# A change to a kernel

A Trainium2 kernel in Tile. Each change is traced through the code before it is run; then its result is given, and at the end why.

## The inputs

From the reference program:

~~~python
kernel_name = 'mk_metaformer_d2_conv_nhwc128_524ca1'
~~~

The reference program's inputs, by name, type and shape:

~~~text
x: float32 [4, 64, 64, 128]
L0_conv_w_qkv: float32 [128, 384]
L0_conv_w_out: float32 [128, 128]
L0_conv_b_out: float32 [128]
L0_ffn_W: float32 [128, 128]
L0_ffn_V: float32 [128, 128]
L0_ffn_gamma: float32 [128]
L0_ffn_beta: float32 [128]
L1_conv_in_proj_w: float32 [512, 128]
L1_conv_conv_w: float32 [256, 1, 3, 3]
L1_conv_conv_b: float32 [256]
L1_conv_x_proj_w: float32 [4, 40, 256]
L1_conv_dt_proj_w: float32 [4, 256, 8]
L1_conv_dt_proj_b: float32 [4, 256]
L1_conv_A_logs: float32 [1024, 16]
L1_conv_Ds: float32 [1024]
L1_conv_norm_g: float32 [256]
L1_conv_norm_b: float32 [256]
L1_conv_out_proj_w: float32 [128, 256]
L1_ffn_gate_w: float32 [64, 128]
L1_ffn_gate_b: float32 [64]
L1_ffn_weight1: float32 [64, 129, 512]
L1_ffn_weight2: float32 [64, 513, 128]
~~~

## The kernel

This version passes the check below. Parts that the changes do not touch are left out, as marked.

~~~python
from contextlib import ExitStack
import concourse.bass as bass
import concourse.tile as tile
from concourse import mybir
from concourse._compat import with_exitstack
from concourse.masks import make_identity
F32 = mybir.dt.float32
AF = mybir.ActivationFunctionType
ALU = mybir.AluOpType
AX = mybir.AxisListType
PSUM = bass.MemoryType.PSUM
DRAM = bass.MemoryType.DRAM
P = 128
B, HW, C = 4, 64, 128
L = HW * HW
CH = 512
NCH = L // CH
RPC = CH // HW
HEADS, DH = 4, 32
D, N, R, K = 256, 16, 8, 4
ND = D // P
NB, BLOCK = 4, 125
DT_ROWS = 0, 96
LP = -(-L // BLOCK) * BLOCK
# ... lines 25 to 29 left out
MOST = 20.0
# ... lines 31 to 40 left out
    mean = ps.tile([P, CH], F32, tag="mm", name="ln_mean")
# ... lines 42 to 48 left out
    var = ps.tile([P, CH], F32, tag="mm", name="ln_var")
# ... lines 50 to 52 left out
    nc.scalar.activation(sd, var, AF.Sqrt, bias=eps)
# ... lines 54 to 56 left out
class Norms:
    def __init__(self, nc, cst, ident, channels, banks=4):
# ... lines 59 to 61 left out
        self.row = cst.tile([P, NCH // 4, P], F32, name="norm_row")
        for a in range(NCH // 4):
            nc.vector.memset(self.mean_at[:, a, a : a + 1], 1.0 / channels)
            for g in range(4):
                rows = slice(32 * g, 32 * g + 32)
                at = 32 * g + a
# ... lines 68 to 71 left out
        return ps.tile([P, CH], F32, tag="norm", name="norm_var", bufs=bufs)
# ... lines 73 to 76 left out
            mean = ps.tile([P, CH], F32, tag="mm", name="norm_mean_ps", bufs=self.banks)
# ... lines 78 to 91 left out
    def end(self, work, var, eps):
        r = work.tile([P, CH], F32, tag="norm_r", name="norm_r")
        self.nc.scalar.activation(r, var, AF.Sqrt, bias=eps)
        self.nc.vector.reciprocal(r, r)
        return r
    def scale(self, ps, r, a, centred):
        nc = self.nc
        step = 4 if self.banks > 3 else 2
        for first in range(0, 4, step):
# ... lines 101 to 103 left out
                each[g] = ps.tile([P, CH], F32, tag="mm", name="norm_each", bufs=self.banks)
# ... lines 105 to 108 left out
def constant(nc, pool, value, name, shape=(P, 1)):
# ... lines 110 to 126 left out
def attention_of_small(ctx, tc, a, x1, flag):
    nc = tc.nc
    cst = ctx.enter_context(tc.tile_pool(name="at_c", bufs=1))
    NJ = L // P
    RING = 8
# ... lines 132 to 134 left out
    ident = cst.tile([P, P], F32, name="ident")
# ... lines 136 to 147 left out
    largest = cst.tile([P, 3, B], F32, name="largest")
# ... lines 149 to 160 left out
    def prepare(b, ln_b, r, big, work, ps):
# ... lines 162 to 164 left out
        sums = work.tile([P, 2, NCH], F32, tag="sums", name="sums")
# ... lines 166 to 181 left out
        norm = work.tile([P, 4, 2], F32, tag="norm", name="norm")
# ... lines 183 to 198 left out
    def attend(stream, work, ps):
        ring = work.tile([P, RING * HEADS, CH], F32, tag="ring", name="ring", bufs=1)
# ... lines 201 to 204 left out
        def scores(tag, size):
# ... lines 206 to 226 left out
            at = 0
# ... lines 228 to 302 left out
        def halves(limit):
            n = 0
            while n < limit and state["halves"] > 0 and ready:
                half = state["half"]
                if n and half == 0 and ready[0][1] == 0:
                    break
                tile = ready[0]
                weighted(half, *tile)
                whole = tile[1] == 0
                if half or whole:
                    ready.pop(0)
                state["half"] = 0 if whole else 1 - half
                state["halves"] -= 4 if whole else 2
                n += 2 if whole else 1
            return n
# ... lines 318 to 320 left out
        turn = 0
# ... lines 322 to 361 left out
    ):
# ... lines 363 to 371 left out
        bound = cst.tile([P, 1], F32, name="bound")
# ... lines 373 to 401 left out
def attention_of_any(ctx, tc, a, x1):
    nc = tc.nc
    cst = ctx.enter_context(tc.tile_pool(name="at_c", bufs=1))
    big = ctx.enter_context(tc.tile_pool(name="at_b", bufs=2))
    work = ctx.enter_context(tc.tile_pool(name="at_w", bufs=2))
    dram = ctx.enter_context(tc.tile_pool(name="at_d", bufs=2, space=DRAM))
    ps = ctx.enter_context(tc.tile_pool(name="at_p", bufs=2, space=PSUM))
    ident = cst.tile([P, P], F32, name="ident")
# ... lines 410 to 417 left out
    NJ = L // P
# ... lines 419 to 425 left out
    def heads(b, p, ln):
# ... lines 427 to 431 left out
        ):
            t = big.tile([P, L], F32, tag=name, name=f"{name}_{b}_{p}")
            sums = work.tile([P, NCH], F32, tag="sums", name="sums")
            for c in range(NCH):
                pt = ps.tile([P, CH], F32, tag="mm", name="qk_ps")
# ... lines 437 to 442 left out
            norm = work.tile([P, 4], F32, tag="norm", name="norm")
# ... lines 444 to 457 left out
            pt = ps.tile([P, 8, 2, DH], F32, tag="mm", name="v_ps")
# ... lines 459 to 468 left out
    def attend(b, p, x, q, k, v):
        part = work.tile([P, 2, NJ, NCH], F32, tag="part", name="part", bufs=1)
# ... lines 471 to 483 left out
        nc.vector.tensor_reduce(top, part, AX.X, ALU.max, negate=True)
        for i in range(2):
            pt = ps.tile([P, CH], F32, tag="mm", name="top_ps")
# ... lines 487 to 530 left out
            pt = ps.tile([P, CH], F32, tag="mm", name="o_ps")
# ... lines 532 to 555 left out
def rnn(ctx, tc, a, x1, x2):
    nc = tc.nc
    cst = ctx.enter_context(tc.tile_pool(name="rn_c", bufs=1))
    ident = cst.tile([P, P], F32, name="ident")
# ... lines 560 to 570 left out
    work = ctx.enter_context(tc.tile_pool(name="rn_w", bufs=2))
# ... lines 572 to 584 left out
    with tc.tile_pool(name="rn_p", bufs=2, space=PSUM) as ps:
        pt = ps.tile([P, CH], F32, tag="one", name="guess_ps", bufs=1)
# ... lines 587 to 589 left out
        for c in range(NCH):
            for b in range(B):
                nc.scalar.activation(
# ... lines 593 to 595 left out
                    bias=guess,
# ... lines 597 to 621 left out
        most = cst.tile([P, 1], F32, name="most")
        nc.vector.reduce_max(most, moved, axis=AX.X)
        pt = ps.tile([P, CH], F32, tag="one", name="most_ps", bufs=1)
        nc.tensor.matmul(pt[0:1, :P], most, ident, start=True, stop=True)
        far = cst.tile([1, 1], F32, name="far")
# ... lines 627 to 631 left out
def rnn_inputs(ctx, tc, a, x1, ident, eps5, z, stats):
    nc = tc.nc
    cst = ctx.enter_context(tc.tile_pool(name="ri_c", bufs=1))
    work = ctx.enter_context(tc.tile_pool(name="ri_w", bufs=2))
    ps = ctx.enter_context(tc.tile_pool(name="ri_p", bufs=2, space=PSUM))
    norms = Norms(nc, cst, ident, C)
    w_ffn = loaded(nc, cst, a["w_ffn"], "w_ffn")
    def centred(b):
# ... lines 640 to 648 left out
        return ln, norms.end(work, var, eps5)
    ahead = centred(0)
    for b in range(B):
# ... lines 652 to 654 left out
        for c in range(NCH):
            if c % 4 == 0:
                norms.scale(ps, r, c // 4, [[ln[:, chunk(c + g)]] for g in range(4)])
            pt = ps.tile([P, CH], F32, tag="wx", name="wx_ps")
            nc.tensor.matmul(pt, w_ffn, ln[:, chunk(c)], start=True, stop=True)
            nc.scalar.copy(z[:, b, chunk(c)], pt)
            nc.vector.bn_stats(stats[:, b * NCH + c, :], z[:, b, chunk(c)])
def one_by_one(tc, ident, vt, z, y, x1, x2):
# ... lines 663 to 666 left out
    ):
# ... lines 668 to 670 left out
        for c in range(L // steps):
            pt = ps.tile([P, steps, B], F32, tag="step", name="step")
            nc.tensor.matmul(
# ... lines 674 to 678 left out
                skip_group_check=True,
            )
            for s in range(steps):
                t = c * steps + s
                nc.tensor.matmul(
# ... lines 684 to 688 left out
                    skip_group_check=True,
# ... lines 690 to 698 left out
def selective_scan(ctx, tc, a, x2, x3):
# ... lines 700 to 706 left out
    us, ys = stored("u"), stored("y")
# ... lines 708 to 711 left out
    scan_inputs(tc, a, x2, us, gates)
# ... lines 713 to 715 left out
    scans(tc, a, us, ys, flag)
    with tc.If(nc.values_load(flag) > 0):
        scans(tc, a, us, ys, None)
    scan_outputs(tc, a, x2, ys, gates, x3)
@with_exitstack
def scan_inputs(ctx, tc, a, x2, us, gates):
    nc = tc.nc
    cst = ctx.enter_context(tc.tile_pool(name="si_c", bufs=1))
    big = ctx.enter_context(tc.tile_pool(name="si_b", bufs=1))
    work = ctx.enter_context(tc.tile_pool(name="si_w", bufs=2))
    ps = ctx.enter_context(tc.tile_pool(name="si_p", bufs=3, space=PSUM))
    ident = cst.tile([P, P], F32, name="ident")
    make_identity(nc, ident)
    norms = Norms(nc, cst, ident, C, banks=3)
    eps6 = constant(nc, cst, 1e-6, "eps6")
    w_in = loaded(nc, cst, a["w_in"], "w_in")
    w_conv = loaded(nc, cst, a["w_conv"], "w_conv")
    zeros = constant(nc, cst, 0.0, "zeros", (P, LP - L))
# ... lines 734 to 736 left out
    ident32 = cst.tile([P, 32], F32, name="ident32")
    b_conv = cst.tile([P, ND, 4], F32, name="b_conv")
    for i in range(4):
        rows = slice(32 * i, 32 * i + 32)
        nc.vector.tensor_copy(ident32[rows], ident[rows, rows])
        nc.sync.dma_start(b_conv[rows], a["b_conv"].rearrange("(r j) h -> j h r", j=32))
    diag = cst.tile([P, ND, 9, 32], F32, name="diag")
    for h in range(ND):
        for n in range(9):
            nc.vector.tensor_scalar_mul(diag[:, h, n, :], ident32, w_conv[:, h, n : n + 1])
    def centred(b):
        ln = big.tile([P, L], F32, tag="ln", name=f"ln_{b}", bufs=2)
        var = norms.begin(ps, 1)
        for n in range(NCH // 4):
            xs = []
            for c in range(4 * n, 4 * n + 4):
                x = work.tile([P, CH], F32, tag="x", name="x", bufs=6)
                nc.sync.dma_start(x, x2[b][:, chunk(c)])
                xs.append([x])
            yield
            yield
            norms.centre(ps, work, var, n, xs, [[ln[:, chunk(4 * n + g)]] for g in range(4)])
            yield
            yield
        centres[b] = ln, norms.end(work, var, eps6)
    def projected(b):
        ln, r = centres[b]
        xin = xins[b] = big.tile([P, ND, L], F32, tag="xin", name=f"xin_{b}", bufs=2)
        for c in range(NCH):
            if c % 4 == 0:
                norms.scale(ps, r, c // 4, [[ln[:, chunk(c + g)]] for g in range(4)])
            z = work.tile([P, ND, CH], F32, tag="z", name="z")
            for h in range(2 * ND):
                pt = ps.tile([P, CH], F32, tag="mm", name="in_ps")
                nc.tensor.matmul(
                    pt, w_in[:, h * P : (h + 1) * P], ln[:, chunk(c)], start=True, stop=True
# ... lines 773 to 778 left out
            yield
    def convolved(b):
        for h in range(ND):
            u = big.tile([P, L], F32, tag="u", name=f"u_{b}", bufs=2)
            image = xins[b][:, h, :].rearrange("p (h w) -> p h w", w=HW)
            for c0 in range(0, NCH, 4):
                if b == images[-1] and c0:
                    pt = [ps.tile([P, CH], F32, tag="mm", name="conv_ps") for _ in range(3)]
                    pt.append(ps.tile([P, CH], F32, tag="norm", name="conv_ps", bufs=1))
# ... lines 788 to 790 left out
                for n, (dy, dx) in enumerate(taps):
                    left, right = max(0, -dx), min(HW, HW - dx)
                    for i in range(4):
                        first = (c0 + i) * RPC
                        top, end = max(first, -dy), min(first + RPC, HW - dy)
                        for r in range(4):
                            rows = slice(32 * r, 32 * r + 32)
                            to = pt[r][32 * i : 32 * i + 32, :].rearrange("p (h w) -> p h w", w=HW)
                            nc.tensor.matmul(
                                to[:, top - first : end - first, left:right],
                                diag[rows, h, 3 * (dy + 1) + dx + 1, :],
                                image[rows, top + dy : end + dy, left + dx : right + dx],
# ... lines 803 to 805 left out
                for r in range(4):
                    for i in range(4):
                        rows = slice(32 * i, 32 * i + 32)
                        nc.scalar.activation(
# ... lines 810 to 812 left out
                            bias=b_conv[rows, h, r : r + 1],
                        )
                yield
# ... lines 816 to 820 left out
            for o, t in enumerate((u, by_columns)):
                nc.sync.dma_start(us[b][o][:, h, :L], t)
                nc.sync.dma_start(us[b][o][:, h, L:], zeros)
    centres, xins = {}, {}
    images = list(range(B))[::-1]
    for _ in centred(images[0]):
        pass
    for nth in range(-1, B):
        others = [
            step(images[n])
            for step, n in ((projected, nth + 1), (centred, nth + 2))
            if n < B
        ]
        for _ in convolved(images[nth]) if nth >= 0 else range(ND * NCH // 4):
            for _ in range(2):
                for other in others:
                    next(other, None)
        for other in others:
            for _ in other:
                pass
@with_exitstack
def scans(ctx, tc, a, us, ys, flag):
    nc = tc.nc
    cst = ctx.enter_context(tc.tile_pool(name="sc_c", bufs=1))
    work = ctx.enter_context(tc.tile_pool(name="sc_w", bufs=2))
    dram = ctx.enter_context(tc.tile_pool(name="sc_d", bufs=4, space=DRAM))
    ps = ctx.enter_context(tc.tile_pool(name="sc_p", bufs=2, space=PSUM))
    T, W, NS, Q = BLOCK, NB * BLOCK, 4, N // 4
    JB = LP // T
# ... lines 850 to 856 stand in the diff
    C_RING = 8
    SKIP = CH - LANE
# ... lines 859 to 871 stand in the diff
    nc.vector.reduce_sum(one, ident[:, R : R + 1 + DT_ROWS[1] : DT_ROWS[1]], axis=AX.X)
    for h, row in enumerate(DT_ROWS):
        nc.sync.dma_start(w_dt[row : row + R + 1], a["w_dt"][:, :, h * P : (h + 1) * P])
    ds = loaded(nc, cst, a["ds"], "ds")
    na = loaded(nc, cst, a["a_logs"], "a_logs")
    nc.scalar.activation(na, na, AF.Exp)
# ... lines 878 to 886 stand in the diff
    products = cst.tile([P, RINGS[2] * 2 * LANE], F32, name="products")
    slots = {id(ring): n for ring, n in zip((decays, states, products), RINGS)}
    zeros = constant(nc, cst, 0.0, "zeros", (P, P))
    dbs = [ps.tile([P, 2 * CH], F32, tag=f"db{i}", name=f"db{i}", bufs=1) for i in range(2)]
    for db in dbs:
        nc.vector.memset(db[:, SKIP : SKIP + 2 * LANE], 0.0)
        ones = bass.AP(db.tensor, db.offset + SKIP, [db.ap[0], [S, 4 * ND + 1], [1, 1]])
        nc.vector.memset(ones, 1.0)
    if flag is None:
        most = constant(nc, cst, MOST, "most")
# ... lines 897 to 915 stand in the diff
            self.back = k >= 2
            self.blocks = list(range(NB))[:: -1 if self.back else 1]
            begin = JB - 1 if self.back else 0
            self.begins = [i for i in range(NB) if (w * NB + i) % JB == begin]
            self.pieces = []
            for b in range(B):
                first, end = max(w * W, b * LP), min(w * W + W, (b + 1) * LP)
                if first < end:
                    self.pieces.append(
                        (b, slice(first - b * LP, end - b * LP), slice(first - w * W, end - w * W))
                    )
            self.data = slice(0, T) if self.back else slice(2, 2 + T)
            self.into = T + 1 if self.back else 1
            self.at = 1 if self.back else 2
            self.outof = 0 if self.back else T + 1
        def order(self, ap):
            return backwards(ap) if self.back else ap
    STEP = (T - 32) // (NS - 1)
    assert STEP * (NS - 1) + 32 == T <= 32 * NS
    def quartered(of, to, turned):
        for half in range(2) if turned else (None,):
            i = NB if half is None else NB // 2
            yield (
                to if half is None else to[:, :, 2 * half : 2 * half + 2],
                bass.AP(
                    of.tensor,
                    of.offset + (0 if half is None else (2 - 2 * half) * T),
# ... lines 943 to 963 stand in the diff
            xd[64 : 64 + N].rearrange("n (i t) -> n i t", i=NB),
        )
        yield -29
        b_rows = work.tile([32 + N, NS, NB, 32], F32, tag="b_rows", name="b_rows", bufs=1)
# ... lines 968 to 987 stand in the diff
        yield -21
# ... lines 989 to 1009 stand in the diff
        for turn, i in ((-14, 0), (-13, 2)):
            yield turn
            nc.vector.tensor_mul(
                v.b_diag[:, i : i + 2].rearrange("p s n t -> p (s n) t"),
                b_ps[:, i : i + 2]
                .rearrange("p s (n o) -> p (s n) o", o=1)
                .to_broadcast([P, 2 * N, 32]),
                ident32.rearrange("p (o t) -> p o t", o=1).to_broadcast([P, 2 * N, 32]),
            )
            h = i // 2
# ... lines 1020 to 1038 stand in the diff
            self.start = NB * g + g % 2
            self.tiles = []
        def decay(self, n):
            v = self.v
            at = 4 * self.q + n
            scale = na[:, v.k, self.h, at : at + 1]
            to, dt = window_of(decays, slice(0, P), self, n, v.at, v.dt[:, self.h])
            nc.scalar.activation(to, dt, AF.Exp, scale=scale)
    class Tile:
        def __init__(self, p, pair, nth):
            self.p, self.pair, self.nth = p, pair, nth
            self.v, self.q = pair[0].v, pair[0].q
            self.block = self.v.blocks[nth]
            self.c_at = p % C_RING * 4 * T
        def load(self):
            nc.sync.dma_start(
                c_ring[:, self.c_at : self.c_at + 4 * T],
                self.v.c_rows[self.block, 4 * self.q : 4 * self.q + 4, :]
                .rearrange("(o n) t -> o (n t)", o=1)
                .to_broadcast([P, 4 * T]),
# ... lines 1059 to 1065 stand in the diff
                nc.vector.memset(self.edge(self.db[:, SKIP:], v.into), 0.0)
            for s in range(NS):
                for h in range(ND):
                    first = 32 * ((self.block + 2 * h) % 4)
                    rows = slice(first, first + 32)
                    bank = self.db[:, SKIP + h * LANE :][:, :LANE]
                    to = v.at + STEP * s
                    b = v.b_other if h else v.b_diag
                    nc.tensor.matmul(
                        bank.rearrange("p (n t) -> p n t", n=4)[:, :, to : to + 32],
                        v.dtu[rows, h, s, :],
                        b[rows, s, 4 * self.q : 4 * self.q + 4, :],
# ... lines 1078 to 1087 stand in the diff
        def slot(self, ring, shift=0):
            at = slot_of(ring, self) + shift
            return ring[:, at : at + 2 * LANE]
        def scan(self):
            order = self.v.order
            shift = 1 if self.v.back else 0
            nc.vector.tensor_tensor_scan(
                order(self.slot(states)),
                order(self.slot(decays, shift)),
                order(self.db[:, SKIP + shift :][:, : 2 * LANE]),
# ... lines 1098 to 1101 left out
        def carry(self):
            if self.nth < NB - 1:
                later = self.pair[0].tiles[self.nth + 1]
            elif self.pair[0].g + Q < len(pairs):
                later = pairs[self.pair[0].g + Q][0].tiles[0]
            else:
                return
            if later.block in later.v.begins:
                last = zeros[:, : 4 * ND].rearrange("p (h n) -> p h n", h=ND)
            else:
                last = self.edge(self.slot(states), self.v.outof)
            nc.scalar.copy(self.edge(later.slot(decays), later.v.into), last)
        def times_c(self):
            first = c_ring[:, self.c_at :]
            c = bass.AP(
                c_ring.tensor, first.offset, [first.ap[0], [0, ND], [T, 4], [1, T]]
            )
            h, to = (
                self.slot(ring).rearrange("p (l n t) -> p l n t", n=4, t=S)[
                    :, :, :, self.v.data
                ]
# ... lines 1123 to 1162 stand in the diff
            v = Window(k, w)
            todo.append(v)
            for q in range(Q):
                pair = [Group(v, h, q, len(pairs)) for h in range(ND)]
                pairs.append(pair)
                for nth in range(NB):
                    t = Tile(pair[0].start + 2 * nth, pair, nth)
                    at[t.p] = t
                    for g in pair:
                        g.tiles.append(t)
    BEFORE = 40
    with tc.manual_schedule():
        running = []
        def projections(p):
            nth, turn = divmod(p + BEFORE, TILES)
            if turn == 0 and nth < len(todo):
                v = todo[nth]
                v.steps, v.starts = project(v), nth * TILES
                v.goes_on = next(v.steps)
                running.append(v)
            for v in list(running):
                while v.goes_on is not None and p - v.starts >= v.goes_on:
                    v.goes_on = next(v.steps, None)
                if v.goes_on is None:
                    running.remove(v)
        def decay(p):
            for g, which in exponentials.get(p % TILES, ()):
                g += p // TILES * Q
                if g in range(len(pairs)):
                    for n in which:
                        pairs[g][n // 4].decay(n % 4)
# ... lines 1194 to 1201 left out
            13: [(4, (3, 4, 5))],
            14: [(4, (6, 7))],
            15: [(5, (0, 1))],
            0: [(1, (2, 3, 4))],
            1: [(1, (5, 6, 7))],
        }
        def before(p):
            w, turn = divmod(p - 13, TILES)
            if turn or w not in range(len(todo)) or todo[w].k == 3:
                return
# ... lines 1212 to 1226 stand in the diff
                if g in range(len(pairs)):
                    sum_of(pairs[g], n)
            w, turn = divmod(p - 23, TILES)
            if turn == 0 and w in range(len(todo)):
                add_other(todo[w])
        def finished(p):
            w, turn = divmod(p - 25, TILES)
            if turn == 0 and w in range(len(todo)):
                finish(todo[w])
        for p in range(-BEFORE, max(at) + 12):
            finished(p)
            if p + 1 in at:
                at[p + 1].fill()
            if p - 1 in at:
                at[p - 1].carry()
            if p in at:
                at[p].scan()
            sums(p)
            if p in at:
                at[p].times_c()
            if p + 5 in at:
                at[p + 5].load()
            before(p)
            decay(p)
            projections(p)
# ... lines 1252 to 1260 stand in the diff
    nc = tc.nc
    cst = ctx.enter_context(tc.tile_pool(name="so_c", bufs=1))
    work = ctx.enter_context(tc.tile_pool(name="so_w", bufs=2))
    ps = ctx.enter_context(tc.tile_pool(name="so_p", bufs=4, space=PSUM))
    ident = cst.tile([P, P], F32, name="ident")
    make_identity(nc, ident)
    norms = Norms(nc, cst, ident, D)
    eps5 = constant(nc, cst, 1e-5, "eps5")
    norm = loaded(nc, cst, a["norm"], "norm")
    w_out = loaded(nc, cst, a["w_out"], "w_out")
    def centred(b):
        by_columns = work.tile([P, ND, L], F32, tag="yc", name=f"yc_{b}", bufs=1)
        nc.sync.dma_start(by_columns, ys[b][1][:, :, :L])
        other = by_columns.rearrange("p d (w h) -> p d h w", w=HW)
        t = work.tile([P, ND, L], F32, tag="t", name=f"ln_y_{b}")
        var = norms.begin(ps, 2)
        for n in range(NCH // 4):
            yn = []
            for c in range(4 * n, 4 * n + 4):
                y = work.tile([P, ND, CH], F32, tag="y", name="y", bufs=5)
                nc.sync.dma_start(y, ys[b][0][:, :, chunk(c)])
                for h in range(ND):
                    rows = y[:, h].rearrange("p (h w) -> p h w", w=HW)
                    nc.vector.tensor_add(rows, rows, other[:, h, c * RPC : (c + 1) * RPC, :])
                yn.append([y[:, h] for h in range(ND)])
# ... lines 1286 to 1293 left out
        return t, norms.end(work, var, eps5)
    ahead = centred(0)
    for b in range(B):
# ... lines 1297 to 1299 left out
        for c in range(NCH):
            t = ln[:, :, chunk(c)]
            if c % 4 == 0:
                norms.scale(
# ... lines 1304 to 1307 left out
            for h in range(ND):
                nc.scalar.activation(
                    t[:, h, :],
                    t[:, h, :],
                    AF.Identity,
                    scale=norm[:, 0, h : h + 1],
                    bias=norm[:, 1, h : h + 1],
# ... lines 1315 to 1317 left out
            for h in range(ND):
                nc.tensor.matmul(
                    pt, w_out[:, h, :], t[:, h, :], start=h == 0, stop=h == ND - 1
# ... lines 1321 to 1326 left out
def experts(ctx, tc, a, x3, out):
    nc = tc.nc
    cst = ctx.enter_context(tc.tile_pool(name="ex_c", bufs=1))
    big = ctx.enter_context(tc.tile_pool(name="ex_b", bufs=1))
    work = ctx.enter_context(tc.tile_pool(name="ex_w", bufs=2))
    ps = ctx.enter_context(tc.tile_pool(name="ex_p", bufs=4, space=PSUM))
    dram = ctx.enter_context(tc.tile_pool(name="ex_d", bufs=1, space=DRAM))
    ident = cst.tile([P, P], F32, name="ident")
    make_identity(nc, ident)
    norms = Norms(nc, cst, ident, C)
# ... lines 1337 to 1346 left out
    for pair in range(B // 2):
        lns = []
        logits = passing.tile([P, L], F32, tag="logits", name="logits")
        for i in range(2):
            b = 2 * pair + i
            x = big.tile([P, L], F32, tag=f"x{b}", name=f"x_{b}")
            nc.sync.dma_start(x, x3[b])
            xs.append(x)
            ln = passing.tile([P, L], F32, tag=f"ln{i}", name=f"ln_{b}")
            lns.append(ln)
# ... lines 1357 to 1362 left out
            r = norms.end(work, var, eps5)
            rows = slice(E * i, E * i + E)
            for c in range(NCH):
                if c % 4 == 0:
                    norms.scale(ps, r, c // 4, views[c // 2 + 1])
                pt = ps.tile([P, CH], F32, tag="mm", name="gate_ps")
# ... lines 1369 to 1371 left out
        nc.vector.tensor_reduce(t[:, 0:1], logits, AX.X, ALU.max, negate=True)
        nc.scalar.activation(logits, logits, AF.Exp, bias=t[:, 0:1], accum_out=t[:, 1:2])
# ... lines 1374 to 1377 left out
        kept = big.tile([P, L], F32, tag=f"kept{pair}", name=f"kept_{pair}")
        nc.vector.match_replace(kept, top, logits, 0.0)
        nc.vector.tensor_sub(kept, logits, kept)
        chosen.append(kept)
        accs = [ps.tile([P, E], F32, tag="acc", name="pool_ps", bufs=2) for _ in range(2)]
        for g in range(L // CH):
# ... lines 1384 to 1388 left out
            for i in range(2):
                pl = ps.tile([P, 4, P], F32, tag="mm", name="ln_t_ps")
# ... lines 1391 to 1393 left out
                nc.scalar.copy(sl, pl)
# ... lines 1395 to 1403 left out
        for i in range(2):
            nc.vector.tensor_copy(pooled[:, :, 2 * pair + i], accs[i])
    G, AHEAD = 4, 6
# ... lines 1407 to 1422 left out
    outs = cst.tile([P, SETS, C], F32, name="outs")
    hidden = {}
    def first_layer(s):
        pt = ps.tile([P, HID], F32, tag="mm", name="h_ps")
# ... lines 1427 to 1437 left out
    def turned(s, h):
        pt = ps.tile([P, NHC, G, 32], F32, tag="mm", name="h_t_ps")
        for n in range(NHC):
            nc.tensor.transpose(
                pt[:, n].rearrange("p g b -> p (g b)"), h[:, n : HID : NHC], ident
            )
        t = work.tile([P, NHC, G, 32], F32, tag="hidden", name="hidden", bufs=3)
        bias = b1[:, :, G * s : G * s + G].rearrange("p n (g o) -> p n g o", o=1)
        nc.vector.tensor_add(t, pt, bias.to_broadcast([P, NHC, G, 32]))
        nc.scalar.activation(t, t, AF.Gelu)
        hidden[s] = t
    def second_layer(s):
        pt = ps.tile([P, C], F32, tag="mw", name="e_ps", bufs=1)
# ... lines 1451 to 1460 left out
        nc.scalar.copy(outs[:, s, :], pt)
    hs = {}
    for s in range(SETS + 2):
# ... lines 1464 to 1467 left out
        if 0 <= s - 1 < SETS:
            turned(s - 1, hs.pop(s - 1))
        if 0 <= s - 2 < SETS:
            second_layer(s - 2)
    turned_outs = dram.tile([P, SETS, C], F32, name="turned_outs")
    nc.sync.dma_start(turned_outs, outs)
    by_expert = []
    for pair in range(B // 2):
        t = work.tile([P, C], F32, tag="by_expert", name="by_expert")
        for i in range(2):
            for g in range(G):
                row = 32 * g + 2 * pair + i
                nc.sync.dma_start(t[E * i + g : E * i + E : G, :], turned_outs[row])
        nc.vector.tensor_add(t, t, b2)
        by_expert.append(t)
    for pair in range(B // 2):
        for c in range(NCH):
            pos = []
            for i in range(2):
                rows = slice(E * i, E * i + E)
                po = ps.tile([P, CH], F32, tag="mm", name="scatter_ps")
                nc.tensor.matmul(
                    po, by_expert[pair][rows], chosen[pair][rows, chunk(c)], start=True, stop=True
                )
                pos.append(po)
            for i in range(2):
                b = 2 * pair + i
# ... lines 1495 to 1508 left out
def laid_out(i):
    import numpy as np
    def heads_of(w):
        w = w.reshape(C, 2, 2, DH)
        return np.concatenate([w, np.zeros_like(w)], axis=3).reshape(C, 2, P)
    def each_head(w):
        pair = heads_of(w)
        out = np.zeros((C, 2, 2, P), w.dtype)
        out[:, :, 0, : P // 2] = pair[:, :, : P // 2]
        out[:, :, 1, P // 2 :] = pair[:, :, P // 2 :]
        return out
    def apart(w):
        out = np.zeros((K, P, D), w.dtype)
        out[:, 32 : 32 + N], out[:, 64 : 64 + N] = w[:, R : R + N], w[:, R + N :]
# ... lines 1523 to 1530 stand in the diff
    gate_b = i["L1_ffn_gate_b"]
    arrays = {
        "x": i["x"].reshape(B * L, C).T,
        "wq": qkv[:, :C],
        "wk": qkv[:, C : 2 * C],
        "wv": qkv[:, 2 * C :],
        "wo": i["L0_conv_w_out"],
        "wq_each": each_head(qkv[:, :C]),
        "wk_pairs": heads_of(qkv[:, C : 2 * C]),
        "wo_pairs": i["L0_conv_w_out"].reshape(2, 2 * DH, C).transpose(1, 0, 2),
        "bo": i["L0_conv_b_out"].reshape(C, 1),
# ... lines 1542 to 1548 stand in the diff
        "w_dt": np.concatenate(
            [i["L1_conv_dt_proj_w"].transpose(2, 0, 1), i["L1_conv_dt_proj_b"][None]], axis=0
# ... lines 1551 to 1560 stand in the diff
        "w2": w2[:, :HID, :].reshape(E, P, NHC * C).transpose(1, 0, 2),
        "b1": w1[:, C, :].reshape(E, P, NHC).transpose(1, 2, 0),
        "b2": np.concatenate([w2[:, HID, :], w2[:, HID, :]], axis=0),
    }
    return {k: np.ascontiguousarray(v) for k, v in arrays.items()}
def kernel(**inputs):
    import numpy as np
    import concourse.bacc as bacc
    from concourse.bass_utils import run_bass_kernel_spmd
    arrays = laid_out({k: np.asarray(v) for k, v in inputs.items()})
    nc = bacc.Bacc("TRN2", target_bir_lowering=False, num_devices=1)
    a = {
        k: nc.dram_tensor(f"in_{k}", v.shape, F32, kind="ExternalInput").ap()
        for k, v in arrays.items()
    }
    out = nc.dram_tensor("out", (C, B * L), F32, kind="ExternalOutput").ap()
# ... lines 1577 to 1580 left out
    return np.ascontiguousarray(got.T).reshape(B, HW, HW, C)
~~~

## The check

Each version is built for the chip and then run in the instruction-level simulator with its race detector on. The run must end, and the outputs must be finite and agree with the reference within bounds. A version can fail by a data race, a semaphore race, a deadlock, NaN or inf, wrong values, a read of memory that it has not written, or a refusal by the build. The simulator fills memory that was never written with NaN and refuses most reads of bytes that still belong to an earlier tile. Tile gives a tile its slot at its first write; tiles of one tag take their slots in the order in which the code first writes them, while other ready work may be reordered; a deadlock over slots is found when the kernel is built.

## Change 1, to the kernel above

~~~diff
--- before.py
+++ after.py
@@ -850,7 +850,7 @@
     NW = B * JB // NB
     assert NW * NB == B * JB
     TILES = Q * NB
-    HALF = P // 2
+    HALF, WH = P // 2, W // 2
     S = T + 2
     LANE = 4 * S
     RINGS = 12, 4, 12
@@ -859,13 +859,9 @@
     ident = cst.tile([P, P], F32, name="ident")
     make_identity(nc, ident)
     ident32 = cst.tile([P, 32], F32, name="ident32")
-    fold = cst.tile([P, HALF], F32, name="fold")
     for i in range(4):
         rows = slice(32 * i, 32 * i + 32)
         nc.vector.tensor_copy(ident32[rows], ident[rows, rows])
-    for i in range(2):
-        rows = slice(HALF * i, HALF * i + HALF)
-        nc.vector.tensor_copy(fold[rows], ident[rows, rows])
     w_x = loaded(nc, cst, a["w_x"], "w_x")
     w_dt = cst.tile([P, K, P], F32, name="w_dt")
     one = cst.tile([P, 1], F32, name="one")
@@ -878,9 +874,9 @@
     nc.vector.tensor_scalar_mul(na, na, -1.0)
     skip = cst.tile([P, ND], F32, name="skip")
     nc.vector.reduce_sum(skip, ds.rearrange("p k h -> p h k"), axis=AX.X)
-    skips = cst.tile([P, ND, HALF], F32, name="skips")
+    skips = cst.tile([P, ND, 32], F32, name="skips")
     for h in range(ND):
-        nc.vector.tensor_scalar_mul(skips[:, h], fold, skip[:, h : h + 1])
+        nc.vector.tensor_scalar_mul(skips[:, h], ident32, skip[:, h : h + 1])
     decays = cst.tile([P, RINGS[0] * 2 * LANE + 1], F32, name="decays")
     nc.vector.memset(decays, 0.0)
     states = cst.tile([P, RINGS[1] * 2 * LANE], F32, name="states")
@@ -897,19 +893,26 @@
     else:
         largest = cst.tile([P, K * NW], F32, name="largest")
     c_ring = cst.tile([P, C_RING * 4 * T], F32, name="c_ring")
-    mm = ps.tile([P, ND, CH], F32, tag="mm", name="mm", bufs=1)
+    ym = ps.tile([P, 4, CH], F32, tag="ym", name="ym", bufs=1)
+    nc.vector.memset(ym, 0.0)
+    y, mm = ym[:, :, :WH], ym[:, :, CH // 2 :]
+    wide = mm[:, :, :WH]
+    def cleared(of):
+        nc.scalar.copy(of, zeros[:, 0:1].rearrange("p (r o) -> p r o", o=1).to_broadcast(list(of.shape)))
     def slot_of(ring, t):
         n = slots[id(ring)]
         if n % (3 * NB) == 0:
             return (t.pair[0].g % (n // NB) * NB + t.nth) * 2 * LANE
         return t.p % n * 2 * LANE
-    def window_of(ring, rows, g, n, at, other):
-        places = [slot_of(ring, g.tiles[g.v.blocks.index(i)]) + g.h * LANE for i in range(NB)]
+    def window_of(ring, rows, g, n, at, other, blocks=range(NB)):
+        places = [slot_of(ring, g.tiles[g.v.blocks.index(i)]) + g.h * LANE for i in blocks]
         first = ring[rows, places[0] + n * S + at :]
         of = bass.AP(
-            ring.tensor, first.offset, [first.ap[0], [places[1] - places[0], NB], [1, T]]
+            ring.tensor,
+            first.offset,
+            [first.ap[0], [places[1] - places[0], len(places)], [1, T]],
         )
-        return of, other.rearrange("p (i t) -> p i t", i=NB)
+        return of, other.rearrange("p (i t) -> p i t", t=T)
     class Window:
         def __init__(self, k, w):
             self.k = k
@@ -943,21 +946,31 @@
                     [of.ap[0], [STEP, NS], [T, i], [1, 32]],
                 ),
             )
+    def halves(of, h):
+        return of[:, h].rearrange("p (j t) -> p j t", j=2)
     def project(v):
         k = v.k
         yield -BEFORE
         v.u = work.tile([P, ND, W], F32, tag="u", name="u")
         for b, of, to in v.pieces:
             nc.sync.dma_start(v.u[:, :, to], us[b][k % 2][:, :, of])
-        x_ps = mm[:, 0]
         for h, turn in enumerate((-33, -31)):
             yield turn
-            nc.tensor.matmul(
-                x_ps[:, :W], w_x[:, h, k, :], v.u[:, h, :], start=h == 0, stop=h == ND - 1
-            )
+            for j in range(2):
+                nc.tensor.matmul(
+                    wide[:, j],
+                    w_x[:, h, k, :],
+                    v.u[:, h, j * WH : (j + 1) * WH],
+                    start=False,
+                    stop=h == ND - 1,
+                    skip_group_check=True,
+                )
         yield -30
         xd = work.tile([P, W], F32, tag="xd", name="xd", bufs=1)
-        nc.scalar.activation(xd, x_ps[:, :W], AF.Identity, bias=one)
+        nc.scalar.activation(
+            xd.rearrange("p (j t) -> p j t", j=2), wide[:, :2], AF.Identity, bias=one
+        )
+        cleared(wide[:, :2])
         v.c_rows = dram.tile([NB, N, T], F32, tag="c", name="c_rows")
         nc.sync.dma_start(
             v.c_rows.rearrange("i n t -> n i t"),
@@ -968,20 +981,28 @@
         for to, of in quartered(xd[32 : 32 + N], b_rows[32:], False):
             nc.scalar.copy(to, of)
         yield -23
-        pts = mm[:, :, :W]
-        for h, row in enumerate(DT_ROWS):
-            rows = slice(row, row + R + 1)
-            nc.tensor.matmul(pts[:, h], w_dt[rows, k, :], xd[rows], start=True, stop=True)
+        for j in range(2):
+            for h, row in enumerate(DT_ROWS):
+                rows = slice(row, row + R + 1)
+                nc.tensor.matmul(
+                    wide[:, 2 * h + j],
+                    w_dt[rows, k, :],
+                    xd[rows, j * WH : (j + 1) * WH],
+                    start=False,
+                    stop=True,
+                    skip_group_check=True,
+                )
         yield -22
         e = work.tile([P, ND, W], F32, tag="e", name="e", bufs=1)
+        parts = e.rearrange("p h (j t) -> p (h j) t", j=2)
         if v is todo[0]:
             nc.scalar.preload_act_table_set("natural_log_exp_and_others")
         if flag is None:
-            nc.scalar.activation(e, pts, AF.Relu, scale=-1.0, bias=most)
+            nc.scalar.activation(parts, wide, AF.Relu, scale=-1.0, bias=most)
             nc.scalar.activation(e, e, AF.Exp, scale=-1.0, bias=most)
         else:
             nth = todo.index(v)
-            nc.scalar.activation(e, pts, AF.Exp, accum_out=largest[:, nth : nth + 1])
+            nc.scalar.activation(parts, wide, AF.Exp, accum_out=largest[:, nth : nth + 1])
         low = work.tile([P, ND * NS * P], F32, tag="low", name="low", bufs=1)
         bound = low[:, : ND * W].rearrange("p (h t) -> p h t", h=ND)
         nc.scalar.activation(bound, e, AF.Copy, scale=-0.5, bias=1.0)
@@ -989,21 +1010,30 @@
         nc.gpsimd.tensor_mul(bound, bound, e)
         if flag is None:
             for h in range(ND):
-                nc.vector.tensor_max(bound[:, h], pts[:, h], bound[:, h])
-        nc.scalar.activation(pts, e, AF.Ln, bias=1.0)
+                nc.vector.tensor_max(halves(bound, h), wide[:, 2 * h : 2 * h + 2], halves(bound, h))
+        nc.scalar.activation(wide, parts, AF.Ln, bias=1.0)
         yield -19
         v.dt = work.tile([P, ND, W], F32, tag="dt", name="dt")
         for h, turn in enumerate((-19, -18)):
             yield turn
-            nc.vector.tensor_max(v.dt[:, h], pts[:, h], bound[:, h])
+            nc.vector.tensor_max(
+                halves(v.dt, h), wide[:, 2 * h : 2 * h + 2], halves(bound, h)
+            )
         yield -17
         dtu = work.tile([P, ND, W], F32, tag="e", name="dtu", bufs=1)
         nc.gpsimd.tensor_mul(dtu, v.dt, v.u)
         yield -15
-        b_ps = mm[:, 1, : NS * N].rearrange("p (s n) -> p s n", s=NS)
+        b_ps = mm[:, 2, : NS * N].rearrange("p (s n) -> p s n", s=NS)
         for i in range(NS):
             part = b_rows[32 : 32 + N, i].rearrange("n i t -> n (i t)")
-            nc.tensor.transpose(b_ps[:, i, :], part, ident[32 : 32 + N, 32 : 32 + N])
+            nc.tensor.matmul(
+                b_ps[:, i, :],
+                part,
+                ident[32 : 32 + N, 32 : 32 + N],
+                start=False,
+                stop=True,
+                skip_group_check=True,
+            )
         yield -14
         v.b_diag = work.tile([P, NS, N, 32], F32, tag="b_diag", name="b_diag")
         quarters = work.tile([P, ND, NS, NB, 32], F32, tag="low", name="quarters", bufs=1)
@@ -1020,19 +1050,29 @@
             for to, of in quartered(dtu[:, h], quarters[:, h], h):
                 nc.scalar.copy(to, of)
         yield -12
+        cleared(mm[:, 2:3, : NS * N])
         v.b_other = work.tile([P, NS, N, 32], F32, tag="b_other", name="b_other")
         for r in range(2):
             to, of = (slice(HALF * x, HALF * x + HALF) for x in (r, 1 - r))
             nc.sync.dma_start(v.b_other[to], v.b_diag[of])
         yield -11
         v.dtu = work.tile([P, ND, NS, P], F32, tag="dtu_t", name="dtu_t")
-        turned = mm.rearrange("p h (s d) -> p h s d", s=NS)
         for h in range(ND):
             for i in range(NS):
                 part = quarters[:, h, i].rearrange("p i t -> p (i t)")
-                nc.tensor.transpose(turned[:, h, i, :], part, ident)
+                at = i % 2 * P
+                nc.tensor.matmul(
+                    mm[:, 2 * h + i // 2, at : at + P],
+                    part,
+                    ident,
+                    start=False,
+                    stop=True,
+                    skip_group_check=True,
+                )
         yield -10
-        nc.scalar.copy(v.dtu, turned)
+        nc.scalar.copy(v.dtu.rearrange("p h (j s) d -> p (h j) (s d)", j=2), mm)
+        yield -9
+        cleared(mm)
     class Group:
         def __init__(self, v, h, q, g):
             self.v, self.h, self.q, self.g = v, h, q, g
@@ -1059,7 +1099,6 @@
             )
         def fill(self):
             self.db = dbs[self.p % 2]
-            y = summed[-1]
             idle = 2 if self.block % 2 else 1
             v = self.v
             if self.p - 2 in at and at[self.p - 2].v.back != v.back:
@@ -1078,10 +1117,15 @@
                         start=True,
                         stop=True,
                     )
-                if y is not None:
+                if summed[-1]:
                     rows = slice(32 * idle, 32 * idle + 32)
                     nc.tensor.matmul(
-                        y[:, idle // 2, :P], zeros[rows], zeros[rows], start=False, stop=False
+                        y[:, idle, :P],
+                        zeros[rows],
+                        zeros[rows],
+                        start=False,
+                        stop=False,
+                        skip_group_check=True,
                     )
         def edge(self, of, at):
             return of[:, : 2 * LANE].rearrange("p (h n t) -> p h n t", h=ND, t=S)[:, :, :, at]
@@ -1123,40 +1167,64 @@
                 for ring in (states, products)
             )
             nc.gpsimd.tensor_mul(to, h, c)
-    summed = [None]
+    summed = [False]
+    def to_y(r, h, j):
+        c = 32 * (2 * h + j)
+        return y[c : c + 32, r, :]
+    def each_tile():
+        for r in range(4):
+            for h in range(ND):
+                for j in range(2):
+                    yield r, h, j
     def sum_of(pair, n):
         v, q = pair[0].v, pair[0].q
         if q == 0 and n == 0:
-            v.y = ps.tile([P, 2, CH], F32, tag="y", name="y", bufs=1)
-            summed.append(v.y)
-        for r in range(2):
-            rows = slice(HALF * r, HALF * r + HALF)
-            for h, g in enumerate(pair):
-                y = v.y[HALF * h : HALF * h + HALF, r, :W]
-                begins = q == 0 and n == 0
-                ends = q == Q - 1 and n == 3
-                of, to = window_of(products, rows, g, n, v.data.start, y)
-                nc.tensor.matmul(to, ident[rows, rows], of, start=begins, stop=ends)
+            summed.append(True)
+        for r, h, j in each_tile():
+            rows = slice(32 * r, 32 * r + 32)
+            of, to = window_of(
+                products, rows, pair[h], n, v.data.start, to_y(r, h, j), (2 * j, 2 * j + 1)
+            )
+            nc.tensor.matmul(
+                to,
+                ident32[rows],
+                of,
+                start=q == 0 and n == 0,
+                stop=q == Q - 1 and n == 3,
+                skip_group_check=True,
+            )
         if n == 3:
-            summed.append(v.y if q < Q - 1 else None)
+            summed.append(q < Q - 1)
     def add_other(v):
         if v.k == 3:
             return
-        for r in range(2):
-            rows = slice(HALF * r, HALF * r + HALF)
-            for h in range(ND):
-                nc.tensor.matmul(
-                    v.y[HALF * h : HALF * h + HALF, r, :W],
-                    skips[rows, h, :] if v.back else ident[rows, rows],
-                    v.other[rows, h, :],
-                    start=False,
-                    stop=False,
-                )
+        for r, h, j in each_tile():
+            rows = slice(32 * r, 32 * r + 32)
+            nc.tensor.matmul(
+                to_y(r, h, j),
+                skips[rows, h, :] if v.back else ident32[rows],
+                v.other[rows, h, j * WH : (j + 1) * WH],
+                start=False,
+                stop=False,
+                skip_group_check=True,
+            )
     def finish(v):
-        v.sum = work.tile([P, ND, W], F32, tag="sum", name="sum", bufs=1)
-        nc.scalar.copy(v.sum, v.y[:, :, :W])
+        v.sum = work.tile([P, 4, WH], F32, tag="sum", name="sum", bufs=1)
+        nc.scalar.copy(v.sum, y)
         for b, of, to in v.pieces:
-            nc.sync.dma_start(ys[b][v.k % 2][:, :, of], v.sum[:, :, to])
+            for j in range(2):
+                first, end = max(to.start, j * WH), min(to.stop, (j + 1) * WH)
+                if first >= end:
+                    continue
+                at = of.start + first - to.start
+                for h in range(ND):
+                    c = 32 * (2 * h + j)
+                    nc.sync.dma_start(
+                        ys[b][v.k % 2][:, h, at : at + end - first].rearrange(
+                            "(r c) t -> c r t", r=4
+                        ),
+                        v.sum[c : c + 32, :, first - j * WH : end - j * WH],
+                    )
     todo, pairs, at = [], [], {}
     for k in (2, 3, 0, 1):
         for w in list(range(NW))[:: -1 if k >= 2 else 1]:
@@ -1212,15 +1280,8 @@
             v = todo[w]
             v.other = work.tile([P, ND, W], F32, tag="sum", name="other", bufs=1)
             for b, of, to in v.pieces:
-                if v.back:
-                    nc.sync.dma_start(v.other[:, :, to], us[b][v.k % 2][:, :, of])
-                    continue
-                for h in range(ND):
-                    for r in range(2):
-                        nc.sync.dma_start(
-                            v.other[HALF * r : HALF * r + HALF, h, to],
-                            ys[b][v.k % 2][HALF * h : HALF * h + HALF, r, of],
-                        )
+                of_all = us if v.back else ys
+                nc.sync.dma_start(v.other[:, :, to], of_all[b][v.k % 2][:, :, of])
         def sums(p):
             g, turn = divmod(p - 10, NB)
             for g, n in ((g, 0), (g, 1)) if turn == 0 else ((g, 2), (g, 3)) if turn == 2 else ():
@@ -1252,9 +1313,9 @@
     if flag is not None:
         high = cst.tile([P, 1], F32, name="high")
         nc.vector.reduce_max(high, largest, axis=AX.X)
-        nc.tensor.matmul(mm[0:1, 0, :P], high, ident, start=True, stop=True)
+        nc.tensor.matmul(ym[0:1, 0, :P], high, ident, start=True, stop=True)
         far = cst.tile([1, 1], F32, name="far")
-        nc.vector.reduce_max(far, mm[0:1, 0, :P], axis=AX.X)
+        nc.vector.reduce_max(far, ym[0:1, 0, :P], axis=AX.X)
         nc.vector.tensor_scalar(flag, far, MOST_EXP, None, ALU.is_gt)
 @with_exitstack
 def scan_outputs(ctx, tc, a, x2, ys, gates, x3):
@@ -1523,8 +1584,6 @@
         for row in DT_ROWS:
             out[:, row : row + R] = w[:, :R]
         return out
-    def turned(w):
-        return w.reshape(*w.shape[:-1], 2, 2, P // 2).swapaxes(-3, -2).reshape(*w.shape)
     qkv = i["L0_conv_w_qkv"]
     ip, cw = i["L1_conv_in_proj_w"], i["L1_conv_conv_w"]
     w1, w2 = i["L1_ffn_weight1"], i["L1_ffn_weight2"]
@@ -1542,7 +1601,7 @@
         "w_ffn": i["L0_ffn_W"].T,
         "v_ffn": i["L0_ffn_V"].T,
         "bn": np.stack([i["L0_ffn_gamma"], i["L0_ffn_beta"]], axis=1),
-        "w_in": np.concatenate([ip[:D].T, turned(ip[D:].T)], axis=1),
+        "w_in": ip.T,
         "w_conv": cw.reshape(ND, P, 9).transpose(1, 0, 2),
         "b_conv": i["L1_conv_conv_b"].reshape(ND, P).T,
         "w_x": apart(i["L1_conv_x_proj_w"]).reshape(K, P, ND, P).transpose(3, 2, 0, 1),
@@ -1551,10 +1610,10 @@
         ),
         "a_logs": i["L1_conv_A_logs"].reshape(K, ND, P, N).transpose(2, 0, 1, 3),
         "ds": i["L1_conv_Ds"].reshape(K, ND, P).transpose(2, 0, 1),
-        "norm": turned(np.stack([i["L1_conv_norm_g"], i["L1_conv_norm_b"]]))
+        "norm": np.stack([i["L1_conv_norm_g"], i["L1_conv_norm_b"]])
         .reshape(2, ND, P)
         .transpose(2, 0, 1),
-        "w_out": turned(i["L1_conv_out_proj_w"]).reshape(C, ND, P).transpose(2, 1, 0),
+        "w_out": i["L1_conv_out_proj_w"].reshape(C, ND, P).transpose(2, 1, 0),
         "w_gate": i["L1_ffn_gate_w"].T,
         "b_gate": np.concatenate([gate_b, gate_b]).reshape(P, 1),
         "w1": w1[:, :C, :].transpose(1, 0, 2),
~~~

### Trace

1. Hunks, roughly in diff order.
- Constants: `WH = W // 2` = 250. `fold` goes, and `skips` becomes [P, ND, 32].
- PSUM: `mm` (2 banks) and tag `y` (2 banks) become one `ym` [P, 4, 512]. `y` is columns 0..249 of each bank, `mm` is columns 256..511, and `wide` is `mm`'s first 250 columns. `cleared` writes zeros through ScalarE.
- `window_of` takes `blocks`.
- `project`: every matmul becomes `start=False`. The transposes become matmuls with an identity. `cleared` calls stand at turns -30, -12 and -9.
- `fill`: the zero matmul goes to `y[:, idle, :P]`.
- `sum_of`, `add_other`, `finish`: 32×32 tiles, with row tile r in bank r and column quadrant 2h+j.
- `before` and `laid_out`: the `turned` channel order is dropped.
- Tail: `ym[0:1, 0, :P]` replaces `mm`.

2. Space. `db0` and `db1` are [P, 1024] fp32, 2 banks each; `ym` is 4 banks. The total is 8 of 8, as 4+2+2 was before. Each matmul output stays inside one bank: `wide[:, j]` is columns 256..505, and `mm[:, 2*h + i//2, at:at+P]` with at 0 or 128 ends at 511. This closes.

3. Channel layout. `to_y(r, h, j)` puts channel 32r+c of half h at partition 32(2h+j)+c, bank r. `ident32` has ident[rows, rows] in each row group, so row 32r+c maps to column c. `finish` writes `v.sum[c : c + 32, :, ...]` to `"(r c) t -> c r t"`, that is, partition c, index r to channel 32r+c. The `ys` order is then plain, so `before` reading with one DMA, `w_in = ip.T`, `norm` and `w_out` all agree.

4. `finish` pieces. A piece with `to` = 0..500 gives j=0: 0..250 and j=1: 250..500, with `at` moving by 250. A split piece, for instance 375..500, skips j=0 by `first >= end`. Indices close.

5. Operands. `tensor_max(halves(bound, h), wide[...], halves(bound, h))` has one PSUM input. GpSimd stays on SBUF. `cleared` reads `zeros`, set before the loop, and writes fp32 PSUM. These are legal.

6. Does a `start=True` of `y` break an open group of `mm` in the same bank? The Trainium skill's PSUM page says that `first_mm` clears the written-bits of the whole 2 KiB bank on the quadrants written, leaving the data. `sum_of` starts at p-10 = 4g with q=0, so p = 16w+10. The x group is open from -33 to -31, that is, p ≡ 15 to p ≡ 1 mod 16. Residue 10 lies outside it, so the group is safe.

7. Do the `start=False` matmuls of `project` always meet either zero data or clear bits? TILES = 16, and window n passes turn t at p = 16n + t. Window 0 by hand:
- p=-33 and -31: x into `wide[:, 0:2]`, zero from `nc.vector.memset(ym, 0.0)`. Correct.
- p=-30: read, then `cleared(wide[:, :2])`.
- p=-23: dt projections into `wide[:, 0..3]`, all zero. Correct, and the bits of these 250 columns are now set on all quadrants.
- after the -21 yield: `nc.scalar.activation(wide, parts, AF.Ln, bias=1.0)` leaves softplus values in all four banks. Engine writes do not touch the bits.
- p=-19 and -18: VectorE reads them into `v.dt`. No `cleared` follows before `yield -17` or `yield -15`; the hunk prints these lines in full.

8. What comes next onto that residue? At p=-15, `b_ps = mm[:, 2, : NS * N]` takes matmuls with `start=False`. Columns 0..63 of that bank hold softplus of half 1, bits set. Could something have cleared the bits between p=-23 and p=-15? Among printed matmuls on `ym`, only `sum_of` has `start=True` inside the loop, first at p=10. `fill` uses `start=True` only on `self.db`, other banks. So the bits are set, and the result is B plus softplus.

9. The same for the others. At p=-17, window 1 (16-33) issues x h=0 into `wide[:, 0:2]`, holding window 0's softplus for half 0 with set bits: it accumulates, and `xd` of window 1 is wrong. At p=-11 `quarters` is turned into `mm`. Banks 0 and 1 were zeroed by window 1's -30 (p=-14). Columns 0..63 of bank 2 were zeroed at -12, but columns 64..249 of bank 2 and 0..249 of bank 3 still hold softplus. `v.dtu` for h=1 becomes dt·u plus an unrelated dt.

10. A middle window, n=5: dt projections at p=57; at p=58 (turn -22) `sums(58)` gives g=12, window 3, q=0, n=0: `start=True` on all four banks and quadrants clears the bits. The softplus data then stand under clear bits, and the matmuls at -15 and -11 and the next window's -33 overwrite. So from window 2 on, the residue is harmless for these uses. Window 1 has its -23 at p=-7 and -15 at p=1, before p=10, so it fails as window 0 does, and window 2's x at p=-1 is also spoiled. The last window has a predecessor's start at its -22 and is sound.

11. Size of the error. Windows 0 and 1 are k=2, `range(NW)[::-1]`, the last 1000 positions of the padded sequence, all in image 3 and its padding. An added dt against dt·u is of the order of the term itself unless u is large, and B and the x projection shift too. Values stay finite: Exp and Ln act on finite sums, and PSUM was memset. The layer norm and later layers carry it to `out`.

12. Row tiles sharing a bank. The Trainium skill warns that different row tiles may not write one bank at once. Sums and the zero matmul keep row tile r in bank r. The dt projection writes bank 1 from row 0 and bank 2 from row 96, and `b_ps` writes bank 2 from row 32. At p ≡ 9 the dt projections are followed by the next `fill`: two db matmuls come before the zero matmul in bank 1 from row tile 1, and for block 0 the first db matmul reuses row tile 0. After `b_ps`, the next window's K=128 x matmul intervenes. An overlap is thus unlikely but not excluded by a printed wait; whether the detector counts it stays open.

13. Engine against engine in one bank: VectorE or ScalarE reads of `mm` meet PE writes of `y` in the same banks. Tile serialises same-bank pairs on two engines within a tensor, so this costs time only.

14. Weighing. The residue of steps 8 and 9 is certain on every schedule, because the first `start=True` on `ym` is written after those matmuls. The row-tile overlap of step 12 is only possible, though it would be met earlier. The forecast is finite but wrong values, from the first windows of the scan.

Verdict before the run: it gives wrong values (chance of passing: 8 in 100).

### Result

The version failed with a data race.

~~~text
PsumBankConflict: PSUM bank conflict (core 0): PE WRITE(ym_57338) and the earlier PE WRITE(ym_57338) both use PSUM bank 6, partitions 0-31, and nothing orders them: the earlier instruction is PE instruction #16014 and engine PE is only synchronized with PE instructions through #15999. PSUM collision: two Tensor Engine matmuls from different row tiles (stationary operands at SBUF partitions 64 and 32, tiling mode 32x128) write the same PSUM bank quadrant (partitions 0-127 and 0-127) without ordering. The PE array runs different row tiles of one tiling mode concurrently; on trn2 this is NRT error 1004 (PSUM_COLLISION) at 4 or more fp32 columns per matmul and silently wrong sums at 1-2 columns.
Prior Instruction I-57834 :  PE Matmult out=[dt.float32@ym_57338_set+1024:[[2048, 128], [1, 128]]] in=[dt.float32@zeros_57328_set+8192:[[128, 32], [1, 128]], dt.float32@zeros_57328_set+8192:[[128, 32], [1, 128]]] start_tensor_calc=False stop_tensor_calc=False tile_size=(32, 128) tile_position=(64, 0) 
Current Instruction I-57893 :  PE Matmult out=[dt.float32@ym_57338_set+1280:[[2048, 128], [1, 16]]] in=[dt.float32@ident_57296_set+4128:[[128, 16], [1, 16]], dt.float32@b_rows_57500_set+16384:[[512, 16], [1, 128]]] start_tensor_calc=False stop_tensor_calc=True tile_size=(32, 128) tile_position=(32, 0) 
~~~

## Trying a fix

Step 12 holds: the zero matmul from partition 64 (I-57834) and `b_ps` from partition 32 (I-57893) share bank 6, `ym`'s bank 2. `idle` must pick row tiles matching dt's, 0 in bank 0 and 3 in bank 3. Steps 8 and 9 still need `wide` cleared.

~~~diff
--- before.py
+++ after.py
@@ -1020,4 +1020,5 @@
                 halves(v.dt, h), wide[:, 2 * h : 2 * h + 2], halves(bound, h)
             )
+        cleared(wide)
         yield -17
         dtu = work.tile([P, ND, W], F32, tag="e", name="dtu", bufs=1)
@@ -1100,5 +1101,5 @@
         def fill(self):
             self.db = dbs[self.p % 2]
-            idle = 2 if self.block % 2 else 1
+            idle = 0 if self.block % 2 else 3
             v = self.v
             if self.p - 2 in at and at[self.p - 2].v.back != v.back:
~~~

Odd blocks fill from row tiles 1 and 3, even ones from 0 and 2, so tiles 0 and 3 are idle there. Bank 2 gets no zero matmul, and dt matches in banks 0 and 3. Clearing at turn -18 precedes the next x at p = 16n-17 and takes no space. Left over: sums in 32×32 mode share banks 1 and 2 with dt and `b_ps` from other rows, which the detector may also refuse. Chance of passing: 72 in 100.

The patched version passed the check.

The pass confirms that, with `idle` 0 or 3, the detector finds no unordered row tiles in one bank; it was not run on a chip. For the reported pair it is enough that the zero matmul stay out of bank 2; the match with dt's row tiles, which the try called a must, was not shown to be needed: ScalarE's copy of `y` in `finish` stands between the last zero matmul and the dt matmuls, and its read of `wide` at turn -22 stands before the next zero matmul. It cures the race and keeps the merged `ym`. `cleared(wide)` removes the residue by the code, but no run tested it alone; it costs a ScalarE write per window. The 32×32 sums raised no refusal.

## Why change 1 failed

Before the change `mm` and `y` had separate banks, so the zero matmul could not meet `b_ps`.

The second fault is read from the code; no run showed it. A matmul with `start=False` adds where the written-bit is set, and an engine write leaves the bits alone. In windows 0 and 1 the softplus values therefore stay under set bits and are added to. Zero data is right with either state of the bits, which is what `cleared(wide)` after the reads supplies.

At 16 and 128 columns the collision gives error 1004 if the two matmuls overlap on a chip; not run.

The trace in hindsight. Step 12 had the right rule and named both `b_ps` (bank 2, row 32) and the zero matmul, but never paired them. It looked only after `b_ps` ("the next window's K=128 x matmul intervenes") and took the zero matmul in bank 1 only. The zero matmul that it puts in the `fill` after the dt projections is not there: `summed` gets False at p ≡ 8, with the last sum of a window, and True again only in `sums` at p ≡ 10, which comes after that `fill`. Setting `idle = 2` and listing the PE work of the last two values of p up to turn -15 would have shown the pair. "Unlikely but not excluded by a printed wait" should have led to a check of each pair for a wait or drain that shows the earlier matmul complete: between row tiles of one mode queue order does not order the writes. Step 14 then ranked it below the residue.

Steps 7 to 9 follow the residue correctly through the printed lines, but the forecast of wrong values in steps 11 and 14 was surer than the evidence. The failing run stopped at the race, and the patched version clears the residue, so neither shows whether its error would have left the bounds. Step 13 holds for engine pairs only.

To carry over. When separate PSUM tiles are merged so that small-K matmuls share banks, list for each bank every writer's stationary start partition, including dummy matmuls for each value of their index, and check the PE work on both sides as far as the nearest wait that shows the earlier matmul complete, not only the next neighbour. Queue order does not separate different row tiles of one mode.
